# A change to a kernel

A Trainium2 kernel in raw Bass. Each change is traced through the code before it is run; then its result is given, and at the end why.

## The inputs

The reference program's inputs, by name, type and shape:

~~~text
x: float32 [512, 512]
src: int32 [16384]
dst: int32 [16384]
edge_type_4: int32 [16384]
edge_weight: float32 [16384]
L0_gnn_W: float32 [512, 512]
L0_gnn_b: float32 [512]
L0_gnn_diffusion_weights: float32 [4]
L1_gnn_W_self: float32 [512, 512]
L1_gnn_b_self: float32 [512]
L1_gnn_W_rel: float32 [4, 512, 512]
L1_gnn_b_rel: float32 [4, 512]
L1_gnn_ln1_g: float32 [512]
L1_gnn_ln1_b: float32 [512]
L1_gnn_ln2_g: float32 [512]
L1_gnn_ln2_b: float32 [512]
L1_gnn_W_ffn1: float32 [512, 1024]
L1_gnn_b_ffn1: float32 [1024]
L1_gnn_W_ffn2: float32 [1024, 512]
L1_gnn_b_ffn2: float32 [512]
L2_gnn_weight: float32 [512, 512]
L2_gnn_bias: float32 [512]
L3_gnn_Wl1: float32 [512, 512]
L3_gnn_bl1: float32 [512]
L3_gnn_Wr1: float32 [512, 512]
L3_gnn_Wl2: float32 [512, 512]
L3_gnn_bl2: float32 [512]
L3_gnn_Wr2: float32 [512, 512]
~~~

## The kernel

This version passes the check below. Parts that the changes do not touch are left out, as marked.

~~~python
from contextlib import ExitStack
import concourse.bass as bass
from concourse import mybir
F32 = mybir.dt.float32
F32R = mybir.dt.float32r
BF16 = mybir.dt.bfloat16
F16 = mybir.dt.float16
I32 = mybir.dt.int32
ALU = mybir.AluOpType
ACT = mybir.ActivationFunctionType
AX = mybir.AxisListType
PE, DVE = mybir.EngineType.PE, mybir.EngineType.DVE
P = 128
# ... lines 14 to 17 left out
NT = N // P
KT = D // P
CH = E // P
V = 3
# ... lines 22 to 48 left out
def gnn_program(nc, x_in, src_in, dst_in, typ_in, wgt_in, w0_in, b0_in, dw_in, wself_in, bself_in, wrel_in, brel_in,
                g1_in, be1_in, g2_in, be2_in, wf1_in, bf1_in, wf2_in, bf2_in, w2_in, b2_in,
                wl1_in, bl1_in, wr1_in, wl2_in, bl2_in, wr2_in, out):
    with ExitStack() as keep:
# ... lines 53 to 58 left out
        ident = sb("ident", [P, P], F32)
        ones = sb("ones", [P, P], F32)
        banks = keep.enter_context(nc.psum_tensor("bank", [P, 8, 512], F32))
# ... lines 62 to 64 left out
        slow_flag = sb("slow_flag", [P, 1], I32)
        def load_flag(engine, kind):
            return engine.to_reg(nc.values_load_multi_w_load_instructions(
                slow_flag[0:1, 0:1], [kind], min_val=0, max_val=1,
# ... lines 69 to 86 left out
        dw_sum = sb("dw_sum", [P, 1], F32)
        b0_loaded, dw_loaded, acc_ready = sem("b0_loaded"), sem("dw_loaded"), sem("acc_ready")
        steps_summed = sem("steps_summed")
        built, early_kept, late_kept = sem("built"), sem("early_kept"), sem("late_kept")
        proj_out, hi_ready, lo_ready, sym_ready = sem("proj_out"), sem("hi_ready"), sem("lo_ready"), sem("sym_ready")
        block = keep.enter_context(nc.Block())
        tails, block_out = build_matrices(nc, sem, sb, block, wall, x, ident, ones, eye, eps, slow_flag, load_flag, banks, psum, slots, h, h_t,
                       both_ways, bias, inv_cnt, hi[0], lo[0], cnt_b, b0, dw, dw_sum, b0_loaded, dw_loaded, acc_ready, steps_summed, built, early_kept, late_kept,
                       proj_out, hi_ready, lo_ready, sym_ready, x_in, src_in, dst_in, typ_in, wgt_in, w0_in, b0_in)
        run_blocks(nc, sem, block, wall, tails, late_kept, block_out, x, ident, ones, eye, eps, load_flag, psum, slots, h, h_t, spare, adj, cnt_r, own_out, both_ways, bias,
                   inv_cnt, hi, lo, b0, dw, dw_sum, b0_loaded, dw_loaded, acc_ready, steps_summed, built, proj_out, hi_ready, lo_ready, sym_ready,
                   dw_in, wself_in, bself_in, wrel_in, brel_in,
                   g1_in, be1_in, g2_in, be2_in, wf1_in, bf1_in, wf2_in, bf2_in, w2_in, b2_in,
                   wl1_in, bl1_in, wr1_in, wl2_in, bl2_in, wr2_in, out)
def build_matrices(nc, sem, sb, block, wall, x, ident, ones, eye, eps, slow_flag, load_flag, banks, psum, slots, h, h_t,
                   both_ways, bias, inv_cnt, hi0, lo0, cnt_b, b0, dw, dw_sum, b0_loaded, dw_loaded, acc_ready, steps_summed, built, early_kept, late_kept,
                   proj_out, hi_ready, lo_ready, sym_ready, x_in, src_in, dst_in, typ_in, wgt_in, w0_in, b0_in):
    def carver(home, flat):
        taken = [0]
        def carve(dt, *shape):
            size = 1
            for n in shape:
                size *= n
            words = size if dt in (F32, I32) else size // 2
            ap = flat[:, taken[0]:taken[0] + words]
            taken[0] += words
            assert taken[0] <= home, (taken[0], home)
            if dt is not F32:
                ap = ap.bitcast(dt)
            names = " ".join(f"a{i}" for i in range(len(shape)))
            return ap.rearrange(f"p ({names}) -> p {names}", **{f"a{i}": n for i, n in enumerate(shape)}) if len(shape) > 1 else ap
        return carve
    if True:
        in_bias = carver(10 * D, bias[:].rearrange("p a n -> p (a n)"))
        tails = in_bias(F32, OUT_R, NT, NB, TAIL)
        w0 = bias[:, 0:KT, :]
        e_int = in_bias(I32, 3, P)
        e_wgt = in_bias(F32, P)
        in_both = carver(2 * N, both_ways[:].rearrange("p a n -> p (a n)"))
        iota_i, zeros = in_both(I32, N), in_both(BF16, N)
        off_row, pair_iota = in_both(I32, CH), in_both(F16, P, 2)
        in_inv = carver(N, inv_cnt[:])
        keys_t, parts, high_i = in_inv(F16, 3, CH), in_inv(BF16, V, CH), in_inv(I32, P)
        e_f32 = in_bias(F32, 4, P)
        off_f, check, base_i, due = in_bias(F32, 1), in_bias(F32, 7), in_bias(I32, 3), in_bias(F32, 1)
        stats, mean_var = in_bias(F32, NT, 6), in_bias(F32, NT, 2)
        std, rstd, shift, eps_root = in_bias(F32, NT), in_bias(F32, NT), in_bias(F32, NT), in_bias(F32, 1)
        in_slots = carver(8 * KT * D, slots[:].rearrange("p a n -> p (a n)"))
        lo_hot, cnt_wgt_hot = in_slots(BF16, RING, G // 2, P, 2), in_slots(BF16, RING, G // 2, OUT_R, NT * WIDE, 2)
        cnt_hot, wgt_hot = cnt_wgt_hot[:, :, :, R], in_slots(BF16, RING, V - 1, G // 2, R, NT * WIDE, 2)
        typ_hot, typ_wgt = in_slots(BF16, CH // 2, R, 2), in_slots(BF16, V, CH // 2, R, 2)
        rest = in_slots(F32, 2, CH)
        in_slow = carver(8 * KT * D, slots[:].rearrange("p a n -> p (a n)"))
        slow_src, slow_key, slow_iota = in_slow(BF16, N), in_slow(BF16, 1 + V, N), in_slow(F16, R, N)
        slow_src_t, slow_key_t, slow_parts = in_slow(F32, CH), in_slow(F32, CH), in_slow(F32, V, CH)
        dst_loaded, src_loaded, typ_loaded, wgt_loaded = (sem(f"{n}_loaded") for n in ("dst", "src", "typ", "wgt"))
        x_loaded = [sem(f"x{t}_loaded") for t in range(NT)]
        w0_loaded = [sem(f"w0{half}_loaded") for half in range(2)]
        const_set, ident_ready, const_ready = sem("const_set"), sem("ident_ready"), sem("const_ready")
        zeros_set, typ_set = sem("zeros_set"), sem("typ_set")
        eye_set, iota_ready = sem("eye_set"), sem("iota_ready")
        keys_ready, keys_t_ready, keys_out = sem("keys_ready"), sem("keys_t_ready"), sem("keys_out")
        plan_in, plan_t_ready, plan_ready = sem("plan_in"), sem("plan_t_ready"), sem("plan_ready")
        parts_ready, chain_sem = sem("parts_ready"), sem("build_chain")
        var_ready, std_ready, shift_ready, h_ready = sem("var0_ready"), sem("std0_ready"), sem("shift0_ready"), sem("h0_ready")
        t_ready, t_out, proj_ready = sem("h0_t_ready"), sem("h0_t_out"), sem("proj_ready")
        cnt_set, hots_ready, chunk_done = sem("cnt_set"), sem("hots_ready"), sem("chunk_done")
        block_out = sem("block_out")
        slow_in, slow_t_ready = sem("slow_in"), sem("slow_t_ready")
        slow_free, slow_ready, slow_sum, slow_out = sem("slow_free"), sem("slow_ready"), sem("slow_sum"), sem("slow_out")
        slow_cnt, slow_cnt_out = sem("slow_cnt"), sem("slow_cnt_out")
        t_bank, keys_bank, plan_bank, proj_bank = psum[0:2], psum[2], psum[3], psum[4:8]
        flat = banks[:].rearrange("p b n -> p (b n)")
        chunked = "(c e) -> c e"
        WHOLE, FRONT, BACK = slice(0, G // 2), slice(0, G // 4), slice(G // 4, G // 2)
        most = slice(0, N - P)
        last = slice(N - P, N)
        def opens(b):
            return max(0, -((LATE - b * DB) // PACE))
        def closes(b):
# ... lines 167 to 177 stand in the diff
            sp.dma_start(w0[:, KT // 2:KT, :], halves[1]).then_inc(w0_loaded[1], 16)
            for t in range(2, NT):
                sp.dma_start(x[:, t, :], x_in[t * P:(t + 1) * P, :]).then_inc(x_loaded[t], 16)
            sp.dma_start(b0[:], b0_in.partition_broadcast(P)).then_inc(b0_loaded, 16)
        @block.gpsimd
        def _(pool):
            pool.memset(zeros, 0.0).then_inc(zeros_set, 1)
            pool.memset(ident[:], 0.0).then_inc(const_set, 1)
            pool.wait_ge(const_set, 1)
            pool.affine_select(out=ident[:], in_=ident[:], compare_op=ALU.not_equal, fill=1.0, base=0,
                               pattern=[[-1, P]], channel_multiplier=1).then_inc(ident_ready, 1)
            pool.iota(due, pattern=[[0, 1]], base=0, channel_multiplier=PACE,
                      allow_small_or_imprecise_dtypes=True).then_inc(const_ready, 1)
            pool.memset(eps[:], EPS).then_inc(const_ready, 1)
            pool.memset(ones[:], 1.0).then_inc(const_ready, 1)
            pool.iota(pair_iota, pattern=[[1, P], [0, 2]], base=0, channel_multiplier=0,
                      allow_small_or_imprecise_dtypes=True).then_inc(const_ready, 1)
            pool.iota(iota_i, pattern=[[1, N]], base=0, channel_multiplier=0).then_inc(iota_ready, 1)
            pool.memset(eye[:], 0.0).then_inc(eye_set, 1)
            pool.wait_ge(eye_set, 1)
            pool.affine_select(out=eye[:], in_=eye[:], compare_op=ALU.not_equal, fill=1.0, base=N - P,
                               pattern=[[-1, 2 * N - P]], channel_multiplier=1).then_inc(eye_set, 1)
        @block.scalar
# ... lines 201 to 206 stand in the diff
                act.wait_ge(t_ready, t + 1)
                act.activation(h_t[:, :, t * P:(t + 1) * P], t_bank[t % 2].rearrange("p (k n) -> p k n", k=KT),
                               ACT.Copy).then_inc(t_out, 1)
            def keep_projection(m):
                act.wait_ge(proj_ready, m + 1)
                act.activation(hi0[:, m, :], proj_bank[m], ACT.Copy).then_inc(hi_ready, 1)
                act.activation(h[:, m, :], proj_bank[m], ACT.Copy).then_inc(proj_out, 1)
            def root(t):
                act.wait_ge(var_ready, t + 1)
                act.activation(std[:, t:t + 1], mean_var[:, t, 1:2], ACT.Sqrt, bias=eps[:]).then_inc(std_ready, 1)
            def normalise(t):
                act.wait_ge(shift_ready, t + 1)
# ... lines 219 to 235 stand in the diff
            for m in range(1, NT):
                keep_projection(m)
            act.wait_ge(plan_ready, 2)
            slow = load_flag(act, mybir.EngineType.Activation)
            def keep_block(b):
                act.wait_ge(chunk_done, closes(b) + 1)
                act.activation(wall[:, :, :, b * DB:(b + 1) * DB].rearrange("p r t d -> p t r d"),
                               block_of(b)[:, :, :, 0:DB], ACT.Copy).then_inc(block_out, 1)
                if b == NB - 1:
                    return
                act.activation(tails[:, :, :, b, :].rearrange("p r t d -> p t r d"),
                               block_of(b)[:, :, :, DB:COLS], ACT.Copy).then_inc(block_out, 1)
            with act.If_eq(slow, 0):
                for b in range(NB):
                    if b == NB - 2:
                        act.wait_ge(late_kept, LATE_COUNTS)
                    keep_block(b)
            with act.If_ne(slow, 0):
                act.activation(eps_root, eps[:], ACT.Sqrt).then_inc(block_out, KEPT)
        @block.vector
        def _(dve):
            links = [0]
            def link(*steps):
                for ins in steps:
                    links[0] += 1
                    ins.then_inc(chain_sem, 1)
                dve.wait_ge(chain_sem, links[0])
            def moments(t):
                dve.wait_ge(x_loaded[t], 16)
                link(dve.bn_stats(stats[:, t, :], x[:, t, :]))
                dve.bn_aggr(mean_var[:, t, :], stats[:, t, :]).then_inc(var_ready, 1)
            def scale_and_shift(t):
                dve.wait_ge(std_ready, t + 1)
                link(dve.reciprocal(rstd[:, t:t + 1], std[:, t:t + 1]))
                dve.tensor_scalar(shift[:, t:t + 1], mean_var[:, t, 0:1], rstd[:, t:t + 1], -1.0, ALU.mult, ALU.mult)\
                    .then_inc(shift_ready, 1)
            lo, cnt_key, kind, apart = (e_f32[:, i, :] for i in range(4))
            base, bank_of, col_of = e_int[:, 0, 0:1], base_i[:, 1:2], base_i[:, 2:3]
            dst, src, typ = (e_int[:, i, :] for i in range(3))
            dve.wait_ge(dst_loaded, 16)
            link(dve.tensor_scalar(bank_of, base, 7 * DB, 5, ALU.bitwise_and, ALU.logical_shift_left),
                 dve.tensor_scalar(col_of, base, DB - 1, None, ALU.bitwise_and),
                 dve.tensor_tensor(apart, dst, base.broadcast_to([P, P]), ALU.subtract))
            dve.tensor_tensor(off_f, bank_of, col_of, ALU.add).then_inc(plan_in, 1)
            dve.wait_ge(src_loaded, 16)
# ... lines 281 to 307 stand in the diff
            dve.wait_ge(keys_out, 1)
            dve.wait_ge(const_ready, 4)
            dve.wait_ge(plan_ready, 2)
            slow = load_flag(dve, DVE)
            def chunks(ap, g, pairs):
                return ap[:, g * G + 2 * pairs.start:g * G + 2 * pairs.stop].rearrange("p (a j) -> p a j", j=2)
            def hot(to, row, g, pairs, n):
                count = pairs.stop - pairs.start
                want = pair_iota[:, 0:n, :].unsqueeze(1).broadcast_to([P, count, n, 2])
                have = chunks(keys_t[:, row, :], g, pairs).unsqueeze(2).broadcast_to([P, count, n, 2])
                return dve.tensor_tensor(to[:, pairs], have, want, ALU.is_equal)
            def weigh(g, v, pairs):
                s, count = g % RING, pairs.stop - pairs.start
                to = cnt_wgt_hot[:, s, pairs, 0:R] if v == 0 else wgt_hot[:, s, v - 1, pairs]
                at = slice(g * G // 2 + pairs.start, g * G // 2 + pairs.stop)
                dve.tensor_tensor(to, cnt_hot[:, s, pairs].unsqueeze(2).broadcast_to([P, count, R, NT * WIDE, 2]),
                                  typ_wgt[:, v, at].unsqueeze(3).broadcast_to([P, count, R, NT * WIDE, 2]),
                                  ALU.mult).then_inc(hots_ready, 1)
            def low_hot(g, pairs):
                hot(lo_hot[:, g % RING], 0, g, pairs, P).then_inc(hots_ready, 1)
            def count_hot(g, pairs):
                hot(cnt_hot[:, g % RING], 1, g, pairs, NT * WIDE).then_inc(cnt_set, 1)
            def hots(g):
                if g >= RING:
                    dve.wait_ge(chunk_done, (g - RING + 1) * G)
                count_hot(g, WHOLE)
                low_hot(g, WHOLE)
                dve.wait_ge(cnt_set, g + 1)
                for v in range(V):
                    weigh(g, v, WHOLE)
            def last_hots(g):
                dve.wait_ge(chunk_done, (g - RING + 1) * G)
                count_hot(g, FRONT)
                count_hot(g, BACK)
                low_hot(g, FRONT)
                dve.wait_ge(cnt_set, g + 2)
                for v in range(V):
                    weigh(g, v, FRONT)
                low_hot(g, BACK)
                for v in range(V):
                    weigh(g, v, BACK)
            def add_tails(first, n, rows):
                dve.wait_ge(block_out, 2 * (first + n) + 2)
                into = wall[:, rows, :, (first + 1) * DB:(first + n + 1) * DB]\
                    .rearrange("p r t (b d) -> p (r t) b d", d=DB)[:, :, :, 0:TAIL]
                return dve.tensor_tensor(into, into, tails[:, rows, :, first:first + n, :].rearrange("p r t b d -> p (r t) b d"),
                                         ALU.add)
            def keep_early_counts():
                dve.tensor_copy(cnt_b[:, :, most], wall[:, R, :, most]).then_inc(early_kept, 1)
            def keep_last_counts():
                upper, lower = block_of(NB - 2)[:, :, R], block_of(NB - 1)[:, :, R]
                dve.wait_ge(chunk_done, CH)
                over = stats[:, :, 0:TAIL]
                link(dve.tensor_copy(over, upper[:, :, DB:COLS]))
                dve.tensor_tensor(cnt_b[:, :, N - 2 * DB:N - 2 * DB + TAIL], upper[:, :, 0:TAIL], tails[:, R, :, NB - 3, :], ALU.add)\
                    .then_inc(late_kept, 1)
                dve.tensor_copy(cnt_b[:, :, N - 2 * DB + TAIL:N - DB], upper[:, :, TAIL:DB]).then_inc(late_kept, 1)
                dve.tensor_tensor(cnt_b[:, :, N - DB:N - DB + TAIL], lower[:, :, 0:TAIL], over, ALU.add).then_inc(late_kept, 1)
                dve.tensor_copy(cnt_b[:, :, N - DB + TAIL:N], lower[:, :, TAIL:DB]).then_inc(late_kept, 1)
            def sum_steps():
                dve.wait_ge(dw_loaded, 16)
                dve.tensor_reduce(dw_sum[:], dw[:], AX.X, ALU.add).then_inc(steps_summed, 1)
            def split_projection(m):
                dve.wait_ge(proj_out, m + 1)
                dve.tensor_tensor(lo0[:, m, :], h[:, m, :], hi0[:, m, :].bitcast(F32), ALU.subtract).then_inc(lo_ready, 1)
            at_branch = links[0]
            with dve.If_eq(slow, 0):
                types = chunks(keys_t[:, 2, :], 0, slice(0, CH // 2)).unsqueeze(2).broadcast_to([P, CH // 2, R, 2])
                kinds = pair_iota[:, 0:R, :].unsqueeze(1).broadcast_to([P, CH // 2, R, 2])
                dve.tensor_tensor(typ_hot, types, kinds, ALU.is_equal).then_inc(typ_set, 1)
                count_hot(0, WHOLE)
                moments(2)
                dve.wait_ge(typ_set, 1)
                for v in range(V):
                    by = chunks(parts[:, v, :], 0, slice(0, CH // 2)).unsqueeze(2).broadcast_to([P, CH // 2, R, 2])
                    dve.tensor_tensor(typ_wgt[:, v], typ_hot, by, ALU.mult).then_inc(typ_set, 1)
                scale_and_shift(2)
                moments(3)
                low_hot(0, WHOLE)
                scale_and_shift(3)
                sum_steps()
                dve.wait_ge(cnt_set, 1)
                dve.wait_ge(typ_set, 1 + V)
                for v in range(V):
                    weigh(0, v, WHOLE)
                for g in range(1, CH // G - 1):
                    hots(g)
                    if g >= 4:
                        add_tails(4 * (g - 4), 4, slice(0, OUT_R))
                last_hots(CH // G - 1)
                link(add_tails(FULL_TAILS, NB // 4 * 3 - FULL_TAILS, slice(R, OUT_R)))
                keep_early_counts()
                split_projection(0)
                link(add_tails(NB // 4 * 3, 5, slice(R, OUT_R)))
                dve.tensor_copy(cnt_b[:, :, last][:, :, 0:P - 2 * DB], wall[:, R, :, N - P:N - 2 * DB]).then_inc(late_kept, 1)
                keep_last_counts()
            with dve.If_ne(slow, 0):
                links[0] = at_branch
                moments(2)
                scale_and_shift(2)
                moments(3)
                scale_and_shift(3)
                dve.tensor_copy(e_f32[:, 0, :], src).then_inc(slow_in, 1)
                dve.scalar_tensor_tensor(e_f32[:, 1, :], typ, float(N), dst, ALU.mult, ALU.add).then_inc(slow_in, 1)
                dve.wait_ge(iota_ready, 1)
                link(dve.tensor_copy(slow_iota[:, 0, :], iota_i))
                for r in range(1, R):
                    link(dve.tensor_scalar(slow_iota[:, r, :], slow_iota[:, 0, :], float(r * N), None, ALU.add))
                dve.wait_ge(parts_ready, 1)
                link(dve.tensor_copy(slow_parts, parts))
                dve.wait_ge(slow_t_ready, 2)
                link(dve.tensor_copy(slow_src_t, keys_bank[:, 0:P]))
                link(dve.tensor_copy(slow_key_t, keys_bank[:, P:2 * P]))
                dve.memset(slow_src, 0.0).then_inc(slow_free, 1)
                with dve.Fori(0, R) as r:
                    with dve.Fori(0, CH) as c:
                        dve.wait_ge(slow_free, r * CH + c + 1)
                        dve.tensor_scalar(slow_src, slow_iota[:, 0, :], slow_src_t[:, bass.ds(c, 1)], None, ALU.is_equal)\
                            .then_inc(slow_ready, 1)
                        for v in range(V):
                            dve.tensor_scalar(slow_key[:, v, :], slow_iota[:, bass.ds(r, 1), :].squeeze(1),
                                              slow_key_t[:, bass.ds(c, 1)], slow_parts[:, v, bass.ds(c, 1)],
                                              ALU.is_equal, ALU.mult).then_inc(slow_ready, 1)
                        dve.tensor_scalar(slow_key[:, V, :], slow_iota[:, bass.ds(r, 1), :].squeeze(1),
                                          slow_key_t[:, bass.ds(c, 1)], None, ALU.is_equal).then_inc(slow_ready, 1)
                    dve.wait_ge(slow_sum, r + 1)
                    for t in range(NT):
                        dve.tensor_copy(wall[:, bass.ds(r, 1), t, :].squeeze(1), psum[t]).then_inc(slow_out, 1)
                dve.wait_ge(slow_cnt, 1)
                for t in range(NT):
                    dve.tensor_copy(wall[:, R, t, :], psum[NT + t]).then_inc(slow_cnt_out, 1)
                split_projection(0)
                dve.wait_ge(proj_out, NT)
                sum_steps()
                link(dve.memset(tails, 0.0))
                dve.wait_ge(slow_cnt_out, NT)
                keep_early_counts()
                dve.tensor_copy(cnt_b[:, :, last], wall[:, R, :, last]).then_inc(late_kept, LATE_COUNTS)
            dve.wait_ge(eye_set, 2)
        @block.tensor
        def _(pe):
            def spin(n):
                for _ in range(n):
                    pe.matmul(psum[7], zeros[:, 0:P], zeros, start=True, stop=True)
# ... lines 452 to 469 stand in the diff
                    pe.wait_ge(t_out, t - 1)
# ... lines 471 to 484 stand in the diff
                    if m == 0 and k % (KT // 2) == 0:
                        pe.wait_ge(w0_loaded[k // (KT // 2)], 16)
                    ins = pe.matmul(proj_bank[m], h_t[:, k, m * P:(m + 1) * P], w0[:, k, :], start=(k == 0), stop=(k == KT - 1))
                    if k == (KT - 2 if m == 0 else KT // 2 - 1) and m + 1 < NT:
                        fill_h(m + 1)
                ins.then_inc(proj_ready, 1)
                if m < EARLY_OFFSETS:
                    if m == 0:
                        pe.wait_ge(plan_ready, 2)
                    at += offsets(m)
            slow = load_flag(pe, PE)
            def zero(b):
                if b >= 8:
                    pe.wait_ge(block_out, 2 * (b - 7))
                elif b >= NT:
                    pe.wait_ge(proj_out, b - NT + 1)
                pe.matmul(psum[b % 8][:, 0:NT * OUT_R * COLS], zeros[:, 0:P], zeros[:, 0:NT * OUT_R * COLS],
                          start=True, stop=False, skip_group_check=True)
            def chunk(c, at):
                s, a, j = c // G % RING, c % G // 2, c % 2
                place = flat[:, bass.ds(at, NT * OUT_R * COLS)].rearrange("p (h r d) -> p h r d", h=NT, r=OUT_R)
                low = lo_hot[:, s, a, :, j]
                pe.matmul(place[:, :, :, 0:WIDE].rearrange("p h r d -> p r h d"), low, cnt_wgt_hot[:, s, a, :, :, j],
                          start=False, stop=False, skip_group_check=True)
                for v in range(V - 1):
                    ins = pe.matmul(place[:, :, 0:R, 0:WIDE].rearrange("p h r d -> p r h d"), low, wgt_hot[:, s, v, a, :, :, j],
                                    start=False, stop=False, skip_group_check=True)
                ins.then_inc(chunk_done, 1)
            with pe.If_eq(slow, 0):
                pe.wait_ge(keys_out, 1)
                pe.wait_ge(parts_ready, 1)
                for g in range(CH // G):
                    if g >= EARLY_OFFSETS:
                        at += offsets(g)
                    for c in range(g * G, (g + 1) * G):
                        for b in range(NB):
                            if opens(b) == c:
                                zero(b)
                        if c % G == 0:
                            pe.wait_ge(hots_ready, (V + 1) * (g + 1))
                        elif c == CH - G // 2:
                            pe.wait_ge(hots_ready, (V + 1) * (g + 2))
                        chunk(c, at[c])
                pe.wait_ge(block_out, 2 * (NB - 4))
            with pe.If_ne(slow, 0):
                pe.wait_ge(proj_out, NT)
                pe.wait_ge(keys_out, 1)
                pe.wait_ge(slow_in, 2)
                for i in range(2):
                    pe.transpose(keys_bank[:, i * P:(i + 1) * P], e_f32[:, i, :], ident[:]).then_inc(slow_t_ready, 1)
                pe.wait_ge(slow_free, 1)
                for t in range(NT):
                    pe.matmul(psum[NT + t], zeros[:, 0:P], zeros, start=True, stop=False)
                with pe.Fori(0, R) as r:
                    for t in range(NT):
                        pe.matmul(psum[t], zeros[:, 0:P], zeros, start=True, stop=False)
                    with pe.Fori(0, CH) as c:
                        pe.wait_ge(slow_ready, (r * CH + c + 1) * (V + 2))
                        for t in range(NT):
                            for v in range(V):
                                pe.matmul(psum[t], slow_src[:, t * P:(t + 1) * P], slow_key[:, v, :], start=False, stop=False)
                            ins = pe.matmul(psum[NT + t], slow_src[:, t * P:(t + 1) * P], slow_key[:, V, :],
                                            start=False, stop=False)
                        ins.then_inc(slow_free, 1)
                    for t in range(NT):
                        ins = pe.matmul(psum[t], zeros[:, 0:P], zeros, start=False, stop=True)
                    ins.then_inc(slow_sum, 1)
                    pe.wait_ge(slow_out, r * NT + NT)
                for t in range(NT):
                    ins = pe.matmul(psum[NT + t], zeros[:, 0:P], zeros, start=False, stop=True)
                ins.then_inc(slow_cnt, 1)
                pe.wait_ge(slow_cnt_out, NT)
            def tile(t):
                return slice(t * P, (t + 1) * P)
            def add_turned(t, s, start=False):
                return pe.matmul(psum[t][:, tile(s)], cnt_b[:, s, tile(t)], ident_b, start=start, stop=False,
                                 skip_group_check=True)
            ident_b = eye[:, N - P:N]
            pe.wait_ge(eye_set, 2)
            pe.wait_ge(early_kept, 1)
# ... lines 565 to 587 left out
def run_blocks(nc, sem, block, wall, tails, late_kept, block_out, x, ident, ones, eye, eps, load_flag, psum, slots, h, h_t, spare, adj, cnt_r, own_out, both_ways, bias,
# ... lines 589 to 591 left out
    with ExitStack() as ctx:
# ... lines 593 to 723 left out
        def _(sp):
            def load_turned(q, ap):
                for quarter in range(QB):
                    into = sage_raw[q][quarter * B:(quarter + 1) * B, :, :].rearrange("p a n -> p (a n)")
                    sp.dma_start(into.rearrange("p (o c) -> p o c", c=D // QB), turned_rows(ap, quarter)).then_inc(sage_loaded[q], 16)
            sp.dma_start(dw[:], row(dw_in)).then_inc(dw_loaded, 16)
            sp.wait_ge(late_kept, LATE_COUNTS)
            sp.dma_start(wself, tiled(wself_in)).then_inc(wrel_loaded[0], 16)
            sp.dma_start(wrel[0], tiled(wrel_in[0])).then_inc(wrel_loaded[1], 16)
            sp.dma_start(wrel[1], tiled(wrel_in[1])).then_inc(wrel_loaded[2], 16)
            sp.wait_ge(built, 2)
            sp.dma_start(bself, row(bself_in)).then_inc(rel_rows_loaded, 16)
            for r in range(R):
                sp.dma_start(brel[r], row(brel_in[r])).then_inc(rel_rows_loaded, 16)
            for to, of in ((g1, g1_in), (be1, be1_in), (g2, g2_in), (be2, be2_in), (bf2, bf2_in)):
                sp.dma_start(to, row(of)).then_inc(rows_loaded, 16)
            sp.dma_start(bf1[:], bf1_in.rearrange("(g p) -> p g", p=P), allow_slow_non_contiguous=True)\
                .then_inc(bf1_loaded, 16)
            for r in range(2, R):
                sp.dma_start(wrel[r], tiled(wrel_in[r])).then_inc(wrel_loaded[r + 1], 16)
            sp.wait_ge(msg_ready, RELS * PRODUCTS)
            sp.dma_start(wf1, tiled(wf1_in)).then_inc(wf1_loaded, 16)
            sp.wait_ge(wgt_deg_ready, 1)
            load_turned(0, wl1_in)
            sp.wait_ge(agg_ready, 2 * GROUPS)
            sp.dma_start(wf2, tiled(wf2_in)).then_inc(wf2_loaded, 16)
# ... lines 750 to 752 left out
            sp.wait_ge(up_ready, PRODUCTS * NT)
            sp.dma_start(w2, tiled(w2_in)).then_inc(w2_loaded, 16)
            for m in range(NT - 1):
                sp.wait_ge(sage_out[1], m + 1)
                sp.dma_start(out[m * P:(m + 1) * P, :], x[:, m, :]).then_inc(out_stored, 16)
            sp.wait_ge(sage_out[1], NT)
            sp.dma_start(out[N - P:N, side[0]], x[:, NT - 1, side[0]]).then_inc(out_stored, 16)
            sp.wait_ge(out_stored, 16 * (NT + 1))
# ... lines 761 to 896 left out
        def _(act):
            def root(n, t):
                act.wait_ge(var_ready[n], (ffn_place(t) if n == MID else t) + 1)
                act.activation(std[:, t:t + 1], mean_var[:, t, 1:2], ACT.Sqrt, bias=eps[:]).then_inc(std_ready[n], 1)
# ... lines 901 to 908 left out
            def empty(use, to, how=ACT.Copy):
                act.wait_ge(t_ready, use + 1)
                act.activation(to, t_bank[use % 2][:].rearrange("p (a n) -> p a n", n=to.shape[-1]) if len(to.shape) == 3
                               else t_bank[use % 2][:], how).then_inc(t_out, 1)
            def empty_h(what, t):
                empty(use_of(what, t), h_t[:, :, t * P:(t + 1) * P], ACT.Relu if what == H_SAGE2 else ACT.Copy)
# ... lines 915 to 923 left out
            for t in range(NT):
                root(TO_REL, t)
# ... lines 926 to 931 left out
            def empty_ffn(t):
                at = ffn_place(t)
                empty(use_of(H_FFN, t), h_t[:, :, at * P:(at + 1) * P])
# ... lines 935 to 945 left out
            for t in FFN_TILES[:2]:
                root(MID, t)
# ... lines 948 to 951 left out
            root(MID, FFN_TILES[2])
            keep_up(0)
            keep_up(1)
            root(MID, FFN_TILES[3])
# ... lines 956 to 967 left out
            for t in range(NT):
                root(OUT_FFN, t)
# ... lines 970 to 992 left out
            root(TO_SAGE, 0)
            norm_relu(TO_SAGE, 0)
            root(TO_SAGE, 1)
            empty_h(H_SAGE1, 0)
            norm_relu(TO_SAGE, 1)
            root(TO_SAGE, 2)
# ... lines 999 to 1001 left out
            root(TO_SAGE, 3)
# ... lines 1003 to 1019 left out
        def _(dve):
            links = [0]
            def link(ins):
                links[0] += 1
                ins.then_inc(chain_sem, 1)
                dve.wait_ge(chain_sem, links[0])
            def moments(n, t, rows):
                link(dve.bn_stats(stats[:, t, :], rows))
                dve.bn_aggr(mean_var[:, t, :], stats[:, t, :]).then_inc(var_ready[n], 1)
            def inverse_std(n, t):
                dve.wait_ge(std_ready[n], (ffn_place(t) if n == MID else t) + 1)
                link(dve.reciprocal(rstd[:, t:t + 1], std[:, t:t + 1]))
            def scale_and_shift(n, t):
                inverse_std(n, t)
                dve.tensor_scalar(shift[:, t:t + 1], mean_var[:, t, 0:1], rstd[:, t:t + 1], -1.0, ALU.mult, ALU.mult)\
                    .then_inc(shift_ready[n], 1)
            def affine_norm(n, t, rows, gain, plus, to):
                inverse_std(n, t)
                link(dve.scalar_tensor_tensor(rows, rows, mean_var[:, t, 0:1], gain, ALU.subtract, ALU.mult))
# ... lines 1039 to 1041 left out
            def symmetric(t):
                dve.wait_ge(sym_ready, t + 1)
                dve.scalar_tensor_tensor(adj[:, t, :], psum[t], 0.0, eye_of(t), ALU.is_gt, ALU.add,
# ... lines 1045 to 1051 left out
            link(dve.tensor_scalar(inv_row[:], row_sum[:], 1.0, None, ALU.max))
            dve.reciprocal(inv_row[:], inv_row[:]).then_inc(inv_row_ready, 1)
            dve.wait_ge(inv_row_ready, 1)
            for i in range(HOPS):
                link(dve.tensor_scalar(dw_inv[:, i, :], inv_row[:], dw[:, i + 1:i + 2], None, ALU.mult))
# ... lines 1057 to 1080 left out
            for m in range(NT):
# ... lines 1082 to 1084 left out
                link(dve.scalar_tensor_tensor(x[:, m, :], h[:, m, :], 0.0, x[:, m, :], ALU.max, ALU.add))
                moments(TO_REL, m, x[:, m, :])
                scale_and_shift(TO_REL, m)
# ... lines 1088 to 1104 left out
            def sum_weights(r, n):
# ... lines 1106 to 1111 left out
                if n == 0:
                    ins = dve.tensor_tensor(s1, a21, a22, ALU.add)
                elif n == 1:
                    ins = dve.tensor_tensor(s2, s1, a11, ALU.subtract)
                elif n == 2:
                    ins = dve.tensor_tensor(a21, a11, a21, ALU.subtract)
                else:
                    ins = dve.tensor_tensor(s4, a12, s2, ALU.subtract)
# ... lines 1120 to 1125 left out
            for q in range(RELS):
# ... lines 1127 to 1132 left out
                link(dve.tensor_tensor(bias_step, rel_bias[q][:, side[0]], rel_bias[q][:, side[1]], ALU.subtract))
# ... lines 1134 to 1162 left out
            link(dve.tensor_scalar(in_degs[:], deg_bank[:, 0:2 * NT], 1.0, None, ALU.max))
            dve.reciprocal(inv_degs[:], in_degs[:]).then_inc(wgt_deg_out, 1)
            def norm_ffn(t):
                moments(MID, t, h[:, t, :])
                affine_norm(MID, t, h[:, t, :], g1, be1, h[:, t, :]).then_inc(h_ready[MID], 1)
            def out_degrees():
                for t in range(NT):
                    ins = dve.scalar_tensor_tensor(linked[:, t, :], count[t], 0.0, eye_of(t), ALU.is_gt, ALU.add, accum_out=out_deg[:, t:t + 1])
                link(ins)
# ... lines 1172 to 1264 left out
            for m in range(NT):
                dve.wait_ge(ffn_biased, ffn_place(m) + 1)
                if m < NT - 1:
# ... lines 1268 to 1270 left out
                    moments(OUT_FFN, m, h[:, m, :])
                else:
                    for i, bank in enumerate((main[m], psum[4])):
# ... lines 1274 to 1276 left out
                        link(dve.bn_stats(stats[:, m - 1 + i, :], h[:, m, side[i]]))
                    dve.bn_aggr(mean_var[:, m, :], stats[:, m - 1:m + 1, :]).then_inc(var_ready[OUT_FFN], 1)
                dve.wait_ge(ln2_biased, m + 1)
                link(affine_norm(OUT_FFN, m, h[:, m, :], g2, x[:, m, :], x[:, m, :]))
                moments(TO_GCN, m, x[:, m, :])
                scale_and_shift(TO_GCN, m)
# ... lines 1283 to 1285 left out
                link(dve.tensor_scalar(h[:, m, :], x[:, m, :], rstd[:, m:m + 1], shift[:, m:m + 1], ALU.mult, ALU.add))
# ... lines 1287 to 1306 left out
            for m in range(NT):
# ... lines 1308 to 1312 left out
                moments(TO_SAGE, m, x[:, m, :])
                if m == NT - 1:
                    sum_nodes(0, 0)
                scale_and_shift(TO_SAGE, m)
# ... lines 1317 to 1365 left out
        def _(pe):
            slow = load_flag(pe, PE)
            def fill(use, blocks):
                if use >= 2:
                    pe.wait_ge(t_out, use - 1)
                for i, b in enumerate(blocks):
                    ins = pe.transpose(t_bank[use % 2][:, i * P:(i + 1) * P], b, ident[:])
# ... lines 1373 to 1459 left out
            for q, n in REL_SEQ[2 * AHEAD:]:
# ... lines 1461 to 1463 left out
                if (q, n) == (RELS - 1, P1):
                    pe.wait_ge(cnt_add, 48)
                    for m in range(NT):
                        ins = product(deg_bank[:, NT + m:NT + m + 1], [(cnt_sum[:, 0, tile(m)], ones[:, 0:1])])
# ... lines 1468 to 1519 left out
            for r in range(R):
# ... lines 1521 to 1530 left out
                if r == 1:
                    pe.wait_ge(wgt_add, 16 * (R + 2))
                    for m in range(NT):
                        ins = product(deg_bank[:, m:m + 1], [(wgt_sum[:, 0, tile(m)], ones[:, 0:1])])
# ... lines 1535 to 1615 left out
            def near(k, q, parts):
                ins = product(main[k][:], [(part[1][:, q, tile(k)], adj[:, q, :]) for part in parts],
                              start=(q == 0 and hi in parts), stop=(q == NT - 1 and lo in parts))
                if q == NT - 1 and lo in parts:
# ... lines 1620 to 1743 left out
~~~

## The check

Each version is built for the chip and then run in the instruction-level simulator with its race detector on. The run must end, and the outputs must be finite and agree with the reference within bounds. A version can fail by a data race, a semaphore race, a deadlock, NaN or inf, wrong values, a read of memory that it has not written, or a refusal by the build. The simulator fills memory that was never written with NaN and refuses most reads of bytes that still belong to an earlier tile. The race detector takes semaphore waits and drains, with what follows from them, as order. Queue order serves between TensorE's matmuls and transposes, except in the row-tile case below; on another engine it does not order a compute instruction's write after an earlier compute instruction's read, whatever the distance. It also counts as data races, when nothing orders them, two engines on one PSUM bank and 32-partition quadrant, reads included; two matmuls from different row tiles of one tiling mode into one bank and quadrant; and two Pool instructions in which different Q7 cores both read or both write the same 16 partitions, the cores being counted from each operand's start partition. A wait on an engine's compute instruction covers its earlier compute instructions. Most reads of SBUF or PSUM bytes last written under another tensor's name are refused, padding included.

## Change 1, to the kernel above

~~~diff
--- before.py
+++ after.py
@@ -167,11 +167,11 @@
             return min(CH - 1, (b * DB + DB - 1 + EARLY) // PACE)
         def block_of(b):
             return psum[b % 8][:, 0:NT * OUT_R * COLS].rearrange("p (h r d) -> p h r d", h=NT, r=OUT_R)
+        check_bank = proj_bank[2]
         @block.sync
         def _(sp):
             sp.dma_start(e_int[:, 0, :], dst_in.rearrange(chunked, e=P)).then_inc(dst_loaded, 16)
             sp.dma_start(x[:, 0, :], x_in[0:P, :]).then_inc(x_loaded[0], 16)
-            sp.dma_start(e_wgt, wgt_in.rearrange(chunked, e=P)).then_inc(wgt_loaded, 16)
             halves = w0_in.rearrange("(a k p) n -> a p k n", p=P, a=2)
             sp.dma_start(w0[:, 0:KT // 2, :], halves[0]).then_inc(w0_loaded[0], 16)
             sp.dma_start(x[:, 1, :], x_in[P:2 * P, :]).then_inc(x_loaded[1], 16)
@@ -201,6 +201,7 @@
         def _(act):
             act.dma_start(e_int[:, 1, :], src_in.rearrange(chunked, e=P)).then_inc(src_loaded, 16)
             act.dma_start(e_int[:, 2, :], typ_in.rearrange(chunked, e=P)).then_inc(typ_loaded, 16)
+            act.dma_start(e_wgt, wgt_in.rearrange(chunked, e=P)).then_inc(wgt_loaded, 16)
             act.wait_ge(const_ready, 2)
             act.activation(eps_root, eps[:], ACT.Sqrt)
             def empty(t):
@@ -219,17 +220,17 @@
                 act.activation(h[:, t, :], x[:, t, :], ACT.Relu, bias=shift[:, t:t + 1], scale=rstd[:, t:t + 1])\
                     .then_inc(h_ready, 1)
             root(0)
+            normalise(0)
+            empty(0)
             act.wait_ge(keys_t_ready, 1)
             act.activation(keys_t, keys_bank[:, 0:3 * P].rearrange("p (a c) -> p a c", a=3), ACT.Copy).then_inc(keys_out, 1)
-            normalise(0)
-            empty(0)
             root(1)
             normalise(1)
             empty(1)
             root(2)
             normalise(2)
+            root(3)
             empty(2)
-            root(3)
             normalise(3)
             keep_projection(0)
             empty(3)
@@ -281,27 +282,28 @@
             link(dve.tensor_scalar(high_i, src, N - P, None, ALU.bitwise_and))
             dve.tensor_tensor(lo, src, high_i, ALU.subtract).then_inc(keys_ready, 1)
             dve.scalar_tensor_tensor(cnt_key, high_i, float(WIDE) / P, apart, ALU.mult, ALU.add).then_inc(keys_ready, 1)
+            moments(0)
             dve.wait_ge(typ_loaded, 16)
             dve.tensor_copy(kind, typ).then_inc(keys_ready, 1)
-            moments(0)
+            scale_and_shift(0)
             dve.wait_ge(const_ready, 1)
             link(dve.tensor_reduce(check[:, 0:1], apart, AX.X, ALU.max),
                  dve.tensor_reduce(check[:, 1:2], apart, AX.X, ALU.min),
                  dve.tensor_tensor(check[:, 2:3], base, due, ALU.subtract))
-            scale_and_shift(0)
             link(dve.tensor_scalar(check[:, 3:4], check[:, 0:1], float(WIDE - 1), None, ALU.is_gt),
                  dve.tensor_scalar(check[:, 4:5], check[:, 2:3], float(LATE), None, ALU.is_gt))
             dve.scalar_tensor_tensor(check[:, 5:6], check[:, 1:2], 0.0, check[:, 3:4], ALU.is_lt, ALU.add).then_inc(plan_in, 1)
             dve.scalar_tensor_tensor(check[:, 6:7], check[:, 2:3], -float(EARLY), check[:, 4:5], ALU.is_lt, ALU.add)\
                 .then_inc(plan_in, 1)
-            dve.wait_ge(plan_t_ready, 3)
+            dve.wait_ge(plan_t_ready, 2)
             wgt_t = plan_bank[:, 0:P]
             dve.tensor_copy(off_row[0:1, :], plan_bank[0:1, P:2 * P]).then_inc(plan_ready, 1)
-            dve.tensor_scalar(slow_flag[:], plan_bank[:, 2 * P:2 * P + 1], 0.0, None, ALU.is_gt).then_inc(plan_ready, 1)
             link(dve.tensor_copy(parts[:, 0, :], wgt_t))
             link(dve.tensor_tensor(rest[:, 0, :], wgt_t, parts[:, 0, :], ALU.subtract))
+            link(dve.tensor_copy(parts[:, 1, :], rest[:, 0, :]))
+            dve.wait_ge(plan_t_ready, 3)
+            dve.tensor_scalar(slow_flag[:], check_bank[:, 0:1], 0.0, None, ALU.is_gt).then_inc(plan_ready, 1)
             moments(1)
-            link(dve.tensor_copy(parts[:, 1, :], rest[:, 0, :]))
             link(dve.tensor_tensor(rest[:, 1, :], rest[:, 0, :], parts[:, 1, :], ALU.subtract))
             scale_and_shift(1)
             dve.tensor_copy(parts[:, 2, :], rest[:, 1, :]).then_inc(parts_ready, 1)
@@ -452,18 +454,15 @@
             pe.wait_ge(zeros_set, 1)
             spin(8)
             pe.wait_ge(ident_ready, 1)
+            pe.wait_ge(plan_in, 1)
+            pe.wait_ge(wgt_loaded, 16)
+            pe.transpose(plan_bank[:, 0:P], e_wgt, ident[:]).then_inc(plan_t_ready, 1)
+            pe.transpose(plan_bank[0:1, P:2 * P], off_f, ident[:]).then_inc(plan_t_ready, 1)
+            spin(2)
             pe.wait_ge(keys_ready, 3)
             for i in range(3):
                 ins = pe.transpose(keys_bank[:, i * P:(i + 1) * P], e_f32[:, i, :], ident[:])
             ins.then_inc(keys_t_ready, 1)
-            spin(4)
-            pe.wait_ge(wgt_loaded, 16)
-            pe.transpose(plan_bank[:, 0:P], e_wgt, ident[:]).then_inc(plan_t_ready, 1)
-            pe.wait_ge(plan_in, 3)
-            pe.wait_ge(const_ready, 3)
-            pe.transpose(plan_bank[0:1, P:2 * P], off_f, ident[:]).then_inc(plan_t_ready, 1)
-            pe.matmul(plan_bank[:, 2 * P:2 * P + 1], ones[:], check[:, 5:6], start=True, stop=False)
-            pe.matmul(plan_bank[:, 2 * P:2 * P + 1], ones[:], check[:, 6:7], start=False, stop=True).then_inc(plan_t_ready, 1)
             def fill_h(t):
                 pe.wait_ge(h_ready, t + 1)
                 if t >= 2:
@@ -471,14 +470,18 @@
                 for k in range(KT):
                     ins = pe.transpose(t_bank[t % 2][:, k * P:(k + 1) * P], h[:, t, k * P:(k + 1) * P], ident[:])
                 ins.then_inc(t_ready, 1)
-            spin(2)
+            spin(1)
             def offsets(g):
                 return nc.values_load_multi_w_load_instructions(
                     off_row[0:1, g * G:(g + 1) * G], [PE], min_val=0, max_val=7 * N + DB - 1,
                     skip_runtime_bounds_check_because="masked to that on the chip")[1]
             at = []
             fill_h(0)
-            spin(3)
+            pe.wait_ge(plan_in, 3)
+            pe.wait_ge(const_ready, 3)
+            pe.matmul(check_bank[:, 0:1], ones[:], check[:, 5:6], start=True, stop=False)
+            pe.matmul(check_bank[:, 0:1], ones[:], check[:, 6:7], start=False, stop=True).then_inc(plan_t_ready, 1)
+            spin(2)
             for m in range(NT):
                 pe.wait_ge(t_out, m + 1)
                 for k in range(KT):
~~~

### Trace

1. The diff, hunk by hunk.
   - `check_bank = proj_bank[2]`, which is `psum[6]`, is a new name. The load of `e_wgt` leaves the SP queue.
   - It is issued from ACT instead, after the `typ` load, on the same semaphore `wgt_loaded`.
   - ACT order: `normalise(0)`, `empty(0)` go ahead of the `keys_t` copy; `root(3)` goes ahead of `empty(2)`.
   - DVE order: `moments(0)` precedes the `kind` copy; `scale_and_shift(0)` precedes the checks. The wait on `plan_t_ready` splits into 2 and 3. `slow_flag` reads `check_bank[:, 0:1]` and comes after the first parts. `parts[:, 1, :]` is made before `moments(1)`.
   - PE order: the `e_wgt` and `off_f` transposes come first, after `plan_in` 1; then the keys. The two flag matmuls move after `fill_h(0)` and go to `psum[6]`. The spins become 2, 1 and 2.

2. `e_wgt`. The DMA increments `wgt_loaded` by 16, the only increment of it, and PE has `pe.wait_ge(wgt_loaded, 16)` before its transpose. No other instruction reads `e_wgt`. The Trainium skill's DMA page says that only the full 16 means that all data has landed, and that is the value waited for. Closed.

3. Does `pe.wait_ge(plan_in, 1)` name the right increment? `plan_in` gets three increments, all from DVE: `off_f` first, then `check[:, 5:6]`, then `check[:, 6:7]`. The value 1 is reached by `off_f`, the operand of the second transpose. `ident_ready` is waited for just before. The later `plan_in` 3 guards both check columns, and `const_ready` 3 covers `due`, `eps` and `ones`. All three waits stand before the matmul that reads `ones`.

4. `plan_t_ready`. PE increments: 1 at the `e_wgt` transpose, 2 at `off_f`, 3 at the second flag matmul. DVE waits for 2, then reads `plan_bank[0:1, P:2P]` and `plan_bank[:, 0:P]`, both written by increments 1 and 2. It waits for 3, then reads `check_bank`. All three increments are on PE's transposes and matmuls, which complete in order, so neither wait can be met by a wrong increment.

5. Bank `psum[3]` while DVE reads it. After increment 2 PE writes `psum[7]` (spin), `psum[2]` (keys), `psum[0]` (`fill_h(0)`), `psum[6]`, and then `psum[4]` and `psum[1]`. The next write of `psum[3]` is `zero(3)` or the slow `psum[t]`. In the fast branch PE first waits for `parts_ready` 1, incremented after every read of `wgt_t`. In the slow branch it waits for `slow_in` 2, which DVE gives later still. No collision.

6. Bank `psum[6]`. PE writes column 0 with `start=True`, then `start=False, stop=True`. The PSUM page of the Trainium skill says that the first clears the bank's bits and overwrites, and that the second adds where the bit is set, so the sum is right. Between the two there is no other write of that bank. DVE reads it after 3. Can projection m=2 write `psum[6]` under that read? After m=0 PE has `pe.wait_ge(plan_ready, 2)` if `EARLY_OFFSETS` is at least 1, a value in left-out lines. Is the order there without it? m=1 begins with `pe.wait_ge(t_out, 2)`, from `empty(1)`, which needs `fill_h(1)`, `h_ready` 2, `shift_ready` 2, and so DVE's `scale_and_shift(1)`, which follows the `slow_flag` instruction. The read is therefore complete before m=1, on either value. The projection's own `start=True` then clears the old column. The spins before it use only `psum[7]`.

7. DVE chains. `moments(0)` links `bn_stats` before `bn_aggr`. `scale_and_shift(0)` waits for `std_ready` 1, which ACT gives after `var_ready` 1, so `mean_var` is visible too. `apart` was linked at its creation. `check[:, 0:3]` are linked before `check[:, 3:5]`, and those before columns 5 and 6. `rest[:, 0]` is linked before `parts[:, 1]`, itself linked before `rest[:, 1]`, linked before `parts[:, 2]`. `parts_ready` still comes last. Every `link` waits for the running count, so the reordering renumbers the chain without a gap; `at_branch` is taken afterwards and the two branches are as before.

8. `keys_ready`: increments 1 (`lo`), 2 (`cnt_key`), 3 (`kind`); PE still waits for 3. `slow_flag` gives `plan_ready` 2 and `off_row` gives 1; DVE, ACT and PE wait for 2 before `load_flag`. For `load_flag(pe, PE)` on the no-offset reading, step 6's chain covers it as well.

9. Deadlock, the first round. DVE goes to `moments(0)` with nothing from PE. ACT `root(0)` gives `std_ready` 1. DVE gives `shift_ready` 1, ACT `normalise(0)` gives `h_ready` 1, then `empty(0)` waits for `t_ready` 1. PE has the plan transposes, the keys (3 met by DVE alone), then `fill_h(0)`, giving `t_ready` 1. None of these needs `keys_out`, which ACT now gives after `empty(0)`. PE waits for `plan_in` 3: DVE supplies it with no PE input. DVE then waits for 3 and PE supplies it before any wait on tile 1. Does `w0_loaded` depend on anything? It is an SP load without waits.

10. Deadlock, middle and last. DVE after `slow_flag` does `moments(1)`, ACT `root(1)`, DVE `scale_and_shift(1)`, ACT `normalise(1)`; `fill_h(1)` gets `h_ready` 2 and `empty(1)` gets `t_ready` 2. DVE's `keys_out` wait is met before ACT's `root(1)`. ACT `root(2)` needs `moments(2)`, `normalise(2)` needs `scale_and_shift(2)`. Then `root(3)` waits for `var_ready` 4 ahead of `empty(2)`: is `moments(3)` behind something that needs `t_out` 3? In the fast branch only typ work and `scale_and_shift(2)` precede it; in the slow branch only `scale_and_shift(2)`. Neither needs `t_out` 3. `empty(2)` then gets `t_ready` 3 from `fill_h(2)`, which needs `h_ready` 3 and `t_out` 1. PE m=2 needs `t_out` 3; `fill_h(3)` needs `h_ready` 4 from `normalise(3)`, waiting only on DVE. `keep_projection(0)` needs `proj_ready` 1, already given; `empty(3)` gives 4 for m=3.

11. ACT against PE in banks. `empty(0)` reads `psum[0]` while PE is at 6, 7, 4 or 1; `fill_h(2)` returns to `psum[0]` only after `t_out` 1. The `keys_t` copy reads `psum[2]` later than before, but PE waits for `keys_out` 1 in both branches before `psum[2]` is rewritten. `h[:, 0, :]` is overwritten by `keep_projection(0)` only after `t_ready` 1. No open pair.

12. Weighing. No fault was found. The riskiest new access is DVE's read of `check_bank[:, 0:1]` in the bank of projection m=2; it is closed by `dve.wait_ge(plan_t_ready, 3)` on one side and by `pe.wait_ge(plan_ready, 2)`, with the `t_out` 2 chain, on the other. The values computed are the same as before. The forecast is a pass.

Verdict before the run: it passes the check (chance of passing: 94 in 100).

### Result

The version passed the check. It also gave the right result on a Trainium2 chip.

## Why change 1 passed

A near version failed with a data race:

~~~text
PsumBankConflict: PSUM bank conflict (core 0): DVE READ(bank) and the earlier PE WRITE(bank) both use PSUM bank 7, partitions 0-31, and nothing orders them: the earlier instruction is PE instruction #24 and engine DVE is only synchronized with PE instructions through #22.
Prior Instruction I-584 :  PE Matmult out=[dt.float32@bank_set+3584:[[4096, 128], [1, 512]]] in=[dt.bfloat16@both_ways_set+1024:[[2048, 128], [1, 512]], dt.bfloat16@both_ways_set+1024:[[2048, 128], [1, 128]]] start_tensor_calc=True stop_tensor_calc=True tile_size=(128, 128) tile_position=(0, 0) 
[cut]
~~~

From that version to this one:

~~~diff
--- before.py
+++ after.py
@@ -168,5 +168,5 @@
         def block_of(b):
             return psum[b % 8][:, 0:NT * OUT_R * COLS].rearrange("p (h r d) -> p h r d", h=NT, r=OUT_R)
-        check_bank = proj_bank[NT - 1]
+        check_bank = proj_bank[2]
         @block.sync
         def _(sp):
~~~

The riskiest place is the bank that receives the slow-flag sums. DVE reads `check_bank[:, 0:1]` after `plan_t_ready` 3, while PE goes straight on to `spin(2)`, whose matmuls write `psum[7]`. In this version `check_bank = proj_bank[2]`, with `proj_bank = psum[4:8]`, is `psum[6]`, so the spins touch another bank. The next PE write of bank 6 is projection m=2. It comes after `pe.wait_ge(t_out, 2)`, whose chain through `empty(1)`, `normalise(1)` and `scale_and_shift(1)` follows DVE's flag read.

The near version used `proj_bank[NT - 1]`, which is bank 7 in the message. PE instructions, counted without waits and with KT = 4 (512 columns in blocks of 128), are 8 spins, 2 plan transposes, 2 spins, 3 key transposes, 1 spin, 4 tile transposes and 2 flag matmuls: 22. DVE's wait covers exactly #22; #24 is then the second matmul of `spin(2)`, and the printed operands `both_ways_set` in bf16 are `zeros`. The DVE read is likely the `slow_flag` instruction, which the cut message does not print. The message gives the rule, and the Trainium skill's PSUM page agrees: two engines on one bank and quadrant must be ordered, whatever the columns.

The trace in hindsight. The forecast was right. Step 6 decided it, with "The spins before it use only `psum[7]`" and the `t_out` 2 chain. It met the left-out `EARLY_OFFSETS` and closed without its value.

Step 11 is false in "while PE is at 6, 7, 4 or 1": `pe.wait_ge(t_out, m + 1)` at m=0 holds banks 4 and 1 until `empty(0)` is done, so only 6 or 7. Step 10 is false in "only typ work and `scale_and_shift(2)` precede it": `count_hot(0, WHOLE)` and `moments(2)` do too in the fast branch, `moments(2)` in the slow one; none needs `t_out` 3. Its "waiting only on DVE" omits `empty(2)` ahead on ACT, which needs PE's `t_ready` 3, and `fill_h(3)`'s `t_out` 2. The pass settles the doubt over `root(3)` before `empty(2)` for the branch that ran.

To carry over. When a small PSUM result moves to another bank, list every later PE write of that whole bank, dummy warm-up matmuls included, and find the wait that orders each after the reader.
